# A change to a kernel

A Trainium2 kernel in raw Bass. Each change is traced through the code before it is run; then its result is given, and at the end why.

## The inputs

From the reference program:

~~~python
kernel_name = 'mk_flamingo_gated_d4_seqx_r8_97fbf6'
~~~

The reference program's inputs, by name, type and shape:

~~~text
x: float32 [2, 512, 128]
ctx_1024: float32 [2, 77, 128]
mask_1x1xSxS2_bk1: bool [1, 1, 512, 77]
mask_BxSx1_ik1: int32 [2, 512, 1]
g_xattn: float32 [4]
g_ffn: float32 [4]
L0_xattn_Wq: float32 [128, 128]
L0_xattn_Wk: float32 [128, 128]
L0_xattn_Wv: float32 [128, 128]
L0_xattn_Wp: float32 [128, 128]
L0_xattn_bp: float32 [128]
L0_xattn_lq1: float32 [4]
L0_xattn_lk1: float32 [4]
L0_xattn_lq2: float32 [4]
L0_xattn_lk2: float32 [4]
L0_xattn_subln_w: float32 [8]
L0_ffn_router_w: float32 [128, 8]
L0_ffn_w1: float32 [8, 128, 512]
L0_ffn_w2: float32 [8, 512, 128]
L1_xattn_Wq: float32 [128, 128]
L1_xattn_bq: float32 [128]
L1_xattn_Wk: float32 [128, 128]
L1_xattn_bk: float32 [128]
L1_xattn_Wv: float32 [128, 128]
L1_xattn_bv: float32 [128]
L1_xattn_Wo: float32 [128, 128]
L1_xattn_bo: float32 [128]
L1_ffn_W_r: float32 [128, 128]
L1_ffn_W_k: float32 [128, 128]
L1_ffn_W_v: float32 [128, 128]
L1_ffn_mu_r: float32 [128]
L1_ffn_mu_k: float32 [128]
L2_xattn_Wq: float32 [128, 128]
L2_xattn_bq: float32 [128]
L2_xattn_Wk: float32 [128, 128]
L2_xattn_bk: float32 [128]
L2_xattn_Wv: float32 [128, 128]
L2_xattn_bv: float32 [128]
L2_xattn_Wo: float32 [128, 128]
L2_xattn_bo: float32 [128]
L2_ffn_router_w: float32 [8, 128]
L2_ffn_router_bias: float32 [8]
L2_ffn_sw1: float32 [128, 256]
L2_ffn_sw3: float32 [128, 256]
L2_ffn_sw2: float32 [256, 128]
L2_ffn_ew1: float32 [8, 128, 128]
L2_ffn_ew2: float32 [8, 128, 128]
L3_xattn_Wq: float32 [128, 128]
L3_xattn_bq: float32 [128]
L3_xattn_Wk: float32 [128, 128]
L3_xattn_bk: float32 [128]
L3_xattn_Wv: float32 [128, 128]
L3_xattn_bv: float32 [128]
L3_xattn_Wo: float32 [128, 128]
L3_xattn_bo: float32 [128]
L3_ffn_mosa_router_w: float32 [128, 8]
L3_ffn_mosa_wqkv: float32 [128, 8, 192]
L3_ffn_mosa_wo: float32 [512, 128]
L3_ffn_dense_wqkv: float32 [128, 8, 192]
L3_ffn_dense_wo: float32 [512, 128]
~~~

## The kernel

This version passes the check below. Parts that the changes do not touch are left out, as marked.

~~~python
from contextlib import ExitStack
import numpy as np
import concourse.bass as bass
from concourse import mybir
F32 = mybir.dt.float32
I32 = mybir.dt.int32
U8 = mybir.dt.uint8
ALU = mybir.AluOpType
ACT = mybir.ActivationFunctionType
AX = mybir.AxisListType
D = 128
B = 2
# ... lines 13 to 24 left out
ATTN = [dict(layer=0, nsub=4, nh=8, scale=0.5),
        dict(layer=2, nsub=2, nh=8, scale=8 ** -0.5),
        dict(layer=3, nsub=2, nh=4, scale=128 ** -0.5)]
# ... lines 28 to 103 left out
FIRST = dict(query=8, q_placed=8, scores=16, max=16, max_turned=8, added=8, turned_scores=48, exps=48, weighed=8,
# ... lines 105 to 185 left out
def build(nc, A, out):
    with ExitStack() as ctx:
        sems = {}
        def S(name):
            if name not in sems:
                sems[name] = ctx.enter_context(nc.semaphore(name))
            return sems[name]
        def sb(name, shape, dt=F32):
            return ctx.enter_context(nc.sbuf_tensor(name, shape, dt))
        PS = ctx.enter_context(nc.psum_tensor("PS", [128, 8, 512], F32))
# ... lines 196 to 384 left out
        def _(pe):
# ... lines 386 to 409 left out
            def context(a, w, vbias):
                c = ATTN[a]
                nsub, chunks = c["nsub"], c["chunks"]
# ... lines 413 to 415 left out
                for s in range(nsub):
# ... lines 417 to 429 left out
            def attention0():
# ... lines 431 to 499 left out
                pe.wait_ge(S("ln_h_1"), 1)
                NU = 4 * B
                scores(0, 0)
                pe.wait_ge(S("l0_k_built"), 8)
                query(1, 4)
                query(2, 5)
                pe.wait_ge(S("l0_v_placed"), 1)
                query(3, 6)
                query(4, 7)
                query(5, 3)
                scores(0, 1)
                pe.wait_ge(S("st_q_placed"), 2)
                query(6, 4)
                pe.wait_ge(S("st_q_placed"), 3)
                query(7, 5)
                pe.wait_ge(S("st_q_placed"), 5)
                turn_max(0)
                scores(1, 0)
                for u in range(NU):
                    pe.wait_ge(S("st_added"), u + 1)
                    if u == 0:
                        pe.wait_ge(S("st_q_placed"), 2 * 4)
                    turned_scores(u, 0)
                    if u + 1 < NU:
                        scores(u + 1, 1)
                    if u > 0:
                        weigh(u - 1, 1)
                        pe.wait_ge(S("st_taken"), u - 1)
                    if u == 7:
                        turn(0)
                    turned_scores(u, 1)
                    if u == 7:
                        project(0)
                    if u + 1 < NU:
                        turn_max(u + 1)
                    if u + 2 < NU:
                        scores(u + 2, 0)
                    if u > 0:
                        pe.wait_ge(S("st_o_placed"), u)
                    weigh(u, 0)
                    if u > 0:
                        if u + 1 < NU:
                            pe.wait_ge(S("st_added"), u + 2)
                        else:
                            pe.wait_ge(S("st_y_placed"), 1)
                        turn_sums(u - 1)
                weigh(NU - 1, 1)
                keep_clock(2, 512)
                pe.wait_ge(S("st_taken"), NU - 1)
                turn_sums(NU - 1)
                ln_centre(1, 0)
                keep_clock(2, 512)
                ln_variance(1, 0)
                mm(PS[:, 2, 0:1], C("center"), V("bp")).then_inc(S("l0_keys"), 1)
                join_x(1, 1)
                keep_clock(3, 512)
                turn(1)
                pe.wait_ge(S("centred"), CENTRED["first"])
                project(1)
                ln_variance(1, 1)
            def query2(b, n, bank):
                pe.wait_ge(S(f"ln_h_{b}"), 5)
                mm(PS[:, bank, :], WIDE[1][:, 0, n * 128:(n + 1) * 128], h[b]).then_inc(S("at_query"), 1)
            def scores2(u, tiles):
                c = ATTN[1]
                b, n = divmod(u, 2)
                if n == 0 and tiles[0] == 0:
                    pe.wait_ge(S("at_k_built"), 2 * (b + 1))
                    pe.wait_ge(S("at_q_placed"), 2 * (b + 1))
                if u + tiles[0] > 0:
                    pe.wait_ge(S("at_left"), TB * u + tiles[0])
                width = c["rows"] // 4
                for t in tiles:
                    for g in range(4):
                        strip = slice(32 * g, 32 * g + 32)
                        last = mm(PS[:, g, (t - tiles[0]) * width:(t - tiles[0]) * width + width],
                                  QA[strip, u, t * 128:(t + 1) * 128], KA[1][strip, b, n, :])
                last.then_inc(S("at_scores"), 1)
            def attention(a, i, w):
                c = ATTN[a]
                nsub, nh = c["nsub"], c["nh"]
                chunks = c["chunks"]
                s_ = lambda n: S("at_" + n)
# ... lines 583 to 588 stand in the diff
                            pe.wait_ge(s_(name), count)
                        elif j == 2 and u == 3:
                            pe.wait_ge(s_("y_placed"), 1)
                    turned = lambda j, t: nc.tensor.transpose(
                        PS[0:chunks[j][1], TURNED_BANK[a][j], t * 128:(t + 1) * 128],
                        WQS[u % 2][:, t, chunks[j][0]:chunks[j][0] + chunks[j][1]], ident)
                    pe.wait_ge(s_("exps"), TB * u + 3)
                    for j in js:
                        for t in range(3):
                            turned(j, t)
                    pe.wait_ge(s_("exps"), TB * u + 4)
                    for j in js:
                        turned(j, 3).then_inc(s_("turned_keys"), 1)
                def weigh(u, j):
                    b, s = units[u]
                    m = chunks[j][1]
                    name, count = copied(a, u, j)
                    pe.wait_ge(s_(name), count)
                    if j == 0 and u > 0:
                        pe.wait_ge(s_("o_taken"), u)
                    width = 64 + nh
                    for t in range(TB):
                        last = mm(PS[:, 6, t * width:(t + 1) * width], WK[a][j][0:m, t * 128:(t + 1) * 128],
                                  VA[a][0:m, b, s % 2, j, :], start=(j == 0 and t == 0), stop=(j == len(chunks) - 1))
                    if j == len(chunks) - 1:
                        last.then_inc(s_("weighed"), 1)
                def turn(b):
                    pe.wait_ge(s_("o_taken"), nsub * (b + 1))
                    if b == 1:
                        pe.wait_ge(s_("y_placed"), 1)
                    for t in range(TB):
                        last = nc.tensor.transpose(PS[:, 7, t * 128:(t + 1) * 128], OT[:, b, 0, t * 128:(t + 1) * 128],
                                                   ident)
                    last.then_inc(s_("turned"), 1)
                def project(b):
                    pe.wait_ge(s_("att_done"), b + 1)
                    if b == 1:
                        join_att(i + 1, 1)
                    mm(PS[:, 7, :], w[:, 3, :], att[:, b, :]).then_inc(s_("projected"), 1)
                def ending(b):
                    yield lambda: turn(b)
                    yield lambda: project(b)
                todo = []
                def step():
                    if todo:
                        todo.pop(0)()
                for u in range(len(units)):
                    more = u + 1 < len(units)
                    if more:
# ... lines 638 to 652 stand in the diff
                    if not more:
# ... lines 654 to 659 stand in the diff
                    if units[u][0] == 1 and u + 1 < len(units):
                        step()
                ln_variance(i + 1, 0)
                step()
                join_x(i + 1, 1)
                step()
            def attention3():
                def query(u, bank):
                    b, s = divmod(u, 2)
                    if s == 0:
                        pe.wait_ge(S(f"ln_h_{b}"), 7)
                    mm(PS[:, bank, :], WIDE[2][:, 0, s * 128:(s + 1) * 128], h[b]).then_inc(S("st_query"), 1)
                def scores(u, half):
                    b, s = divmod(u, 2)
                    pe.wait_ge(S("st_q_placed"), FIRST["q_placed"] + u + 1)
                    if u or half:
                        pe.wait_ge(S("st_max"), FIRST["max"] + 2 * u + half)
                    for t in (2 * half, 2 * half + 1):
                        for z in range(2):
                            rows = slice(64 * z, 64 * z + 64)
                            last = mm(PS[:, ROW_BANKS[z], t % 2 * 154:t % 2 * 154 + 154], QA[rows, u, t * 128:(t + 1) * 128],
                                      KD3[rows, b, s, :])
                    last.then_inc(S("st_scores"), 1)
                def turn_max(u):
                    pe.wait_ge(S("st_max"), FIRST["max"] + 2 * u + 2)
                    for t in range(TB):
                        last = nc.tensor.transpose(PS[:, MAX_BANK, t * 128:(t + 1) * 128], mxn3[:, t, :], ident)
                    last.then_inc(S("st_max_turned"), 1)
                def turned_scores(u):
                    b, s = divmod(u, 2)
                    pe.wait_ge(S("st_added"), FIRST["added"] + u + 1)
                    if u:
                        pe.wait_ge(S("st_exps"), FIRST["exps"] + 2 * u)
                    else:
                        pe.wait_ge(S("st_q_placed"), FIRST["q_placed"] + NU3)
                    for g in range(4):
                        rows = slice(32 * g, 32 * g + 32)
                        last = mm(PS[0:SK, KEY_BANKS[g], :], KA[2][rows, b, s, :], QA[rows, u, :])
                    last.then_inc(S("st_turned_scores"), 1)
                def weigh(u):
                    b, s = divmod(u, 2)
                    pe.wait_ge(S("st_exps"), FIRST["exps"] + 2 * u + 2)
                    if u:
                        pe.wait_ge(S("st_taken"), FIRST["taken"] + u)
                    for g in range(4):
                        last = mm(PS[32 * g:32 * g + 32, SUM_BANK, :], va3[:, b, 4 * s + g, :], PX[u % 2][0:SK, g, :])
                    last.then_inc(S("st_weighed"), 1)
                def turn_sums(u):
                    pe.wait_ge(S("st_o_placed"), FIRST["o_placed"] + u + 1)
                    for t in range(TB):
                        last = nc.tensor.transpose(PS[:, SUM_BANK, t * 128:(t + 1) * 128], oT3[:, t * 128:(t + 1) * 128], ident)
                    last.then_inc(S("st_turned_sums"), 1)
                layernorm(6)
                pe.wait_ge(S("at_k_placed"), 2)
                query(0, 4)
                query(1, 7)
                pe.wait_ge(S("l3_set"), 2 + 5)
                pe.wait_ge(S("pool_set"), POOL_SET["last"])
                pe.wait_ge(S("l3_set"), 2 + 5 + 1)
                pe.wait_ge(S("ln_h_1"), 7)
                scores(0, 0)
                query(2, 6)
                scores(0, 1)
                query(3, SUM_BANK)
                turn_max(0)
                scores(1, 0)
                for u in range(NU3):
                    if u == 3:
                        turn3(0)
                    turned_scores(u)
                    if u + 1 < NU3:
                        scores(u + 1, 1)
                    if u == 3:
                        pe.wait_ge(S("st_att_done"), FIRST["att_done"] + 1)
                        join_att(7, 0)
                    if u > 0:
                        turn_sums(u - 1)
                    if u + 1 < NU3:
                        turn_max(u + 1)
                    if u + 2 < NU3:
# ... lines 740 to 842 left out
            def between():
# ... lines 844 to 892 left out
                query2(0, 0, 4)
                query2(0, 1, 5)
# ... lines 895 to 901 left out
            def experts():
# ... lines 903 to 941 left out
                pe.wait_ge(S("ln_h_1"), 6)
# ... lines 943 to 952 left out
            def final_layer():
# ... lines 954 to 992 left out
                def turn(n):
                    pe.wait_ge(S("d_exps"), 2 * tiles_done(n))
                    if n == 0:
                        pe.wait_ge(S("ln_h_1"), 8)
# ... lines 997 to 1148 left out
                pe.wait_ge(S("ln_h_1"), 8)
# ... lines 1150 to 1158 left out
                    turn(n - 1)
                    filler(fill(n, 1))
                    if n == NS - 1:
                        last_sparse()
                    if n > 1:
                        weigh(n - 2)
                    filler(fill(n, 2))
                    if n % 3 == 1 and n // 3 + 2 < PAIRS:
                        prepare(n // 3 + 2)
                last_dense(0, 1, 2)
                weigh(NS - 1)
                filler(("spread", PAIRS - 1))
                last_dense(3)
            attention0()
            moe()
            between()
            attention(1, 4, wa2)
            experts()
            attention3()
            final_layer()
        @block.scalar
        def _(act):
            A_ = nc.scalar.activation
            link = Chain(act, "act_own")
            def ln_squares(i, b):
                act.wait_ge(S(f"ln_centered_{b}"), i + 1)
                at = CENTRED_BIAS.get((i, b))
                plus = {} if at is None else dict(bias=small[:, at:at + 1])
                A_(sq[:, b, :], PS[:, centre_bank(i, b), :], ACT.Square, **plus).then_inc(S(f"ln_sq_{b}"), 1)
            def ln_root(i, b):
                act.wait_ge(S(f"ln_var_{b}"), i + 1)
                link(A_(xc[:, b, :], PS[:, spread_bank(i, b), :], ACT.Ln, bias=C("eps")))
                A_(xc[:, b, :], xc[:, b, :], ACT.Exp, scale=-0.5).then_inc(S(f"ln_rstd_{b}"), 1)
            def norm(i, b):
                ln_squares(i, b)
                ln_root(i, b)
            def layernorm(i):
                for b in range(B):
                    ln_squares(i, b)
                for b in range(B):
                    ln_root(i, b)
            def bias(name, s):
                at = COLS[name][0] - COLS["bq2"][0] + s
                return padded[:, at:at + 1]
            def context(a, kbias, kfunc, obias):
                nsub = ATTN[a]["nsub"]
                s_ = lambda n: S("at_" + n)
                act.wait_ge(s_("keys"), before(a, "keys") + 1)
                act.wait_ge(S("bias_padded"), 16 * 4)
                A_(small[:, 11 + a:12 + a], PS[:, KBANK[a], 400:401], ACT.Identity, bias=V(obias))
                for s in range(nsub):
                    src = PS[:, KBANK[a], s * 154:s * 154 + 154]
                    dst = (kT if a == 1 else KA3)[:, s, :]
                    last = A_(dst, src, kfunc, bias=bias(kbias, s))
                last.then_inc(s_("k_placed"), 1)
            def place2(b, n, bank):
                act.wait_ge(S("at_query"), 2 * b + n + 1)
                A_(QA[:, 2 * b + n, :], PS[:, bank, :], ACT.Identity, bias=bias("bq2", n)).then_inc(S("at_q_placed"), 1)
            def weights2(u, t):
                act.wait_ge(S("at_pool_diffs"), TB * u + t + 1)
                tile = WQS[u % 2][:, t, :]
                A_(tile, tile, ACT.Exp, scale=ATTN[1]["scale"]).then_inc(S("at_exps"), 1)
            def attention(a, i):
                c = ATTN[a]
                nsub = c["nsub"]
                s_ = lambda n: S("at_" + n)
                units = [(b, s) for b in range(B) for s in range(nsub)]
                chunks = c["chunks"]
                def project(b):
                    act.wait_ge(s_("projected"), b + 1)
                    A_(yb[:, b, :], PS[:, 7, :], ACT.Identity, bias=small[:, 11 + a:12 + a]).then_inc(s_("y_placed"), 1)
                todo = []
                def step():
                    if todo:
                        todo.pop(0)()
                nothing = lambda: None
                def copy(u, j):
                    m = chunks[j][1]
                    act.wait_ge(s_("turned_keys"), u * len(chunks) + j + 1)
                    nc.scalar.copy(WK[a][j][0:m, :], PS[0:m, TURNED_BANK[a][j], :]).then_inc(s_("by_act"), 1)
# ... lines 1239 to 1255 stand in the diff
                        todo += [lambda b=b: project(b)]
                    if b == 1 and u + 1 < len(units):
                        step()
                norm(i + 1, 0)
                ln_squares(i + 1, 1)
                while todo:
                    step()
            def attention3():
                def place(u, bank):
                    act.wait_ge(S("st_query"), FIRST["query"] + u + 1)
                    A_(QA[:, u, :], PS[:, bank, :], ACT.Identity, bias=bias("bq3", u % 2)).then_inc(S("st_q_placed"), 1)
                def weights(u):
                    act.wait_ge(S("st_turned_scores"), FIRST["turned_scores"] + u + 1)
                    for g in (0, 2):
                        A_(PX[u % 2][0:SK, g:g + 2, :], PS[0:SK, KEY_BANKS[g]:KEY_BANKS[g] + 2, :], ACT.Exp,
                           scale=ATTN[2]["scale"]).then_inc(S("st_exps"), 1)
                        if u == 3 and g == 0:
                            ln_squares(7, 0)
                def sums(u):
                    act.wait_ge(S("st_weighed"), FIRST["weighed"] + u + 1)
                    nc.scalar.copy(oT3, PS[:, SUM_BANK, :]).then_inc(S("st_o_placed"), 1)
                layernorm(6)
                for u, bank in enumerate((4, 7, 6, SUM_BANK)):
                    place(u, bank)
                for u in range(NU3):
                    weights(u)
                    if u == 3:
                        ln_root(7, 0)
                    sums(u)
            def attention0():
                def place(u, bank):
                    act.wait_ge(S("st_query"), u + 1)
                    nc.scalar.copy(QA0[:, u, :], PS[0:WIDE0, bank, :]).then_inc(S("st_q_placed"), 1)
                def weights(u, c):
                    for g in range(NG):
                        m = chunk0(g, c)[1]
                        act.wait_ge(S("st_turned_scores"), 6 * u + 3 * c + g + 1)
                        A_(P0[3 * c + g][0:m, :], PS[0:m, 3 + g, :], ACT.Exp, scale=0.5).then_inc(S("st_exps"), 1)
                def root(b):
                    act.wait_ge(S("l0_rms_summed"), b + 1)
                    link(A_(rms[:, b, :], rms[:, b, :], ACT.Ln, scale=1.0 / 8.0, bias=C("eps")))
                    A_(rmsr[:, b, :, :], rms[:, b, :].rearrange("p (t n) -> p t n", t=TB), ACT.Exp,
                       scale=-0.5).then_inc(S("l0_rms_r"), 1)
                def project(b):
                    act.wait_ge(S("st_projected"), b + 1)
                    A_(yb[:, b, :], PS[:, 7, :], ACT.Identity, bias=V("bp")).then_inc(S("st_y_placed"), 1)
                for b in range(B):
                    ln_squares(0, b)
                arrived(act, "cols")
                A_(tg[:], V("g"), ACT.Tanh).then_inc(S("gates"), 1)
                act.preload_act_table_set(ROOTS)
                for b in range(B):
                    ln_root(0, b)
                act.wait_ge(S("lam_dots"), 2)
                A_(small[:, 2:4], small[:, 0:2], ACT.Exp).then_inc(S("gates"), 1)
                for u, bank in enumerate((7, 4, 5, 6, 7, 3, 4, 5)):
                    place(u, bank)
                def sums(u):
                    act.wait_ge(S("st_weighed"), u + 1)
                    nc.scalar.copy(oT, PS[0:WIDE0, 6, :]).then_inc(S("st_o_placed"), 1)
                for u in range(4 * B):
                    weights(u, 0)
                    if u == 6:
                        root(0)
                    if u > 0:
                        sums(u - 1)
                    weights(u, 1)
                    if u == 7:
                        project(0)
                sums(4 * B - 1)
                norm(1, 0)
                root(1)
                ln_squares(1, 1)
                project(1)
            def moe():
                ln_root(1, 1)
                for b in range(B):
                    act.wait_ge(S("moe_logits"), b + 1)
                    nc.scalar.copy(htok[:, b * TB:(b + 1) * TB, :],
                                   PS[:, 4 + b, :].rearrange("p (t f) -> p t f", t=TB)).then_inc(S("moe_htok"), 1)
# ... lines 1336 to 1357 left out
            def between():
# ... lines 1359 to 1384 left out
                place2(0, 0, 4)
                place2(0, 1, 5)
# ... lines 1387 to 1515 left out
        def _(dve):
# ... lines 1517 to 1576 left out
            def attention(a, i, layer):
                c = ATTN[a]
                nsub, nh = c["nsub"], c["nh"]
                chunks = c["chunks"]
                s_ = lambda n: S("at_" + n)
                units = [(b, s) for b in range(B) for s in range(nsub)]
# ... lines 1583 to 1606 left out
                for u, (b, s) in enumerate(units):
# ... lines 1608 to 1616 left out
                    if s == nsub - 1:
# ... lines 1618 to 2141 left out
        def _(pool):
# ... lines 2143 to 2150 left out
            def build(b):
                if b == 0:
                    pool.wait_ge(S("at_k_placed"), 1)
                for s in range(ATTN[1]["nsub"]):
# ... lines 2155 to 2166 left out
            def differences():
                for u in range(B * ATTN[1]["nsub"]):
# ... lines 2169 to 2318 left out
~~~

## The check

Each version is built for the chip and then run in the instruction-level simulator with its race detector on. The run must end, and the outputs must be finite and agree with the reference within bounds. A version can fail by a data race, a semaphore race, a deadlock, NaN or inf, wrong values, a read of memory that it has not written, or a refusal by the build. The simulator fills memory that was never written with NaN and refuses most reads of bytes that still belong to an earlier tile. The race detector takes semaphore waits and drains, with what follows from them, as order. Queue order serves between TensorE's matmuls and transposes, except in the row-tile case below; on another engine it does not order a compute instruction's write after an earlier compute instruction's read, whatever the distance. It also counts as data races, when nothing orders them, two engines on one PSUM bank and 32-partition quadrant, reads included; two matmuls from different row tiles of one tiling mode into one bank and quadrant; and two Pool instructions in which different Q7 cores both read or both write the same 16 partitions, the cores being counted from each operand's start partition. A wait on an engine's compute instruction covers its earlier compute instructions. Most reads of SBUF or PSUM bytes last written under another tensor's name are refused, padding included.

## Change 1, to the kernel above

~~~diff
--- before.py
+++ after.py
@@ -583,6 +583,8 @@
                 units = [(b, s) for b in range(B) for s in range(nsub)]
                 pe.wait_ge(S("pool_set"), POOL_SET["ones"])
                 def turn_keys(u, *js):
+                    if u == 1 and js[0] == 0:
+                        pe.wait_ge(s_("q_placed"), nsub * B)
                     for j in js:
                         if j >= 3:
                             name, count = copied(a, u, j - 2)
@@ -638,15 +640,15 @@
                         scores2(u + 1, (0, 1))
                     if u == 0:
                         turn_keys(u, 0, 1)
-                        query2(1, 0, 6)
-                        query2(1, 1, 7)
-                        pe.wait_ge(s_("q_placed"), nsub * B)
+                        pe.wait_ge(S("ln_h_1"), 5)
                         turn_keys(u, 2)
                     else:
                         turn_keys(u, 0, 1, 2)
                     turn_keys(u, 3)
                     weigh(u, 0)
                     turn_keys(u, 4)
+                    if u == 0:
+                        query2(1, 0, 4)
                     weigh(u, 1)
                     if more:
                         scores2(u + 1, (2, 3))
@@ -654,6 +656,9 @@
                         ln_centre(i + 1, 0)
                     for j in range(2, len(chunks)):
                         weigh(u, j)
+                        if u == 0 and j == 2:
+                            pe.wait_ge(s_("q_placed"), 3)
+                            query2(1, 1, 4)
                     step()
                     if units[u][1] == nsub - 1:
                         todo += ending(units[u][0])
@@ -1239,17 +1244,18 @@
                 for u, (b, s) in enumerate(units):
                     more = u + 1 < len(units)
                     copy(u, 1)
-                    if u == 0:
-                        place2(1, 0, 6)
-                        place2(1, 1, 7)
                     copy(u, 2)
                     if more:
                         weights2(u + 1, 0)
                     copy(u, 3)
                     copy(u, 4)
+                    if u == 0:
+                        place2(1, 0, 4)
                     if more:
                         for t in range(1, TB):
                             weights2(u + 1, t)
+                            if u == 0 and t == 1:
+                                place2(1, 1, 4)
                     step()
                     if s == nsub - 1:
                         todo += [nothing]
~~~

### Trace

1. The hunks in order.
- PE `turn_keys`: at u = 1 with first chunk 0, a new wait `at_q_placed >= nsub * B` = 4.
- PE main loop, u = 0: `query2(1, 0, 6)`, `query2(1, 1, 7)` and the wait for 4 leave; `ln_h_1 >= 5` enters; `query2(1, 0, 4)` comes after `turn_keys(0, 4)`.
- PE: after `weigh(0, 2)`, a wait `at_q_placed >= 3` and `query2(1, 1, 4)`.
- ACT: `place2(1, 0, 6)` and `place2(1, 1, 7)` leave the place after `copy(0, 1)`; `place2(1, 0, 4)` follows `copy(0, 4)`, and `place2(1, 1, 4)` follows `weights2(1, 1)`.
The bytes touched are PSUM banks 4, 6 and 7, QA[:, 2] and QA[:, 3]; the semaphores are at_query, at_q_placed and ln_h_1.

2. Counts. `query2` increments at_query in the order (0,0), (0,1), (1,0), (1,1), giving 1, 2, 3, 4. `place2(1, 0, 4)` waits `2 * b + n + 1` = 3 and `place2(1, 1, 4)` waits 4. Placements raise at_q_placed to 3 and then 4. The order on PE and on ACT is the same, so the pairings are right, and both pass bank 4.

3. Does the removed pair take an order from banks 6 and 7? Before, `query2(1, 0, 6)` was the first write there, guarded by `pe.wait_ge(S(f"ln_h_{b}"), 5)`. Now `turn_keys(0, 2)` and `weigh(0, 0)` are the first writers. The replacement `pe.wait_ge(S("ln_h_1"), 5)` stands before both, so the older readers of those banks are covered just as for the removed queries. The removed wait for 4 protected ACT's reads of the queries in banks 6 and 7, and those reads are gone.

4. Which chunk holds bank 4? TURNED_BANK is left out. The printed waits give its form: for j >= 3 the guard is `copied(a, u, j - 2)`, so chunk 3 shares with 1 and chunk 4 with 2. `elif j == 2 and u == 3` waits y_placed, which is ACT's read of bank 7, so chunks 2 and 4 fit bank 7. Scores take 0 to 3 and `weigh` takes 6. That leaves 4 and 5 for chunk 0 and for chunks 1 and 3. Which is which is not printed; the new waits fit chunk 0 in bank 4.

5. Is `query2(1, 0, 4)` safe against chunk 0's reader? Order on PE at u = 0: scores2(1, (0, 1)), turn_keys 0 and 1, ln_h_1, turn_keys 2, 3, `weigh(0, 0)`, turn_keys 4, the query. `weigh(0, 0)` begins with `copied(a, 0, 0)`, so chunk 0's copy out of its bank is complete before the query writes. With chunk 0 in bank 4 this closes. Were bank 4 that of chunks 1 and 3, chunk 3's transposes would still await `copy(0, 3)` and be overwritten, since the next guard, `weigh(0, 3)`, comes later. The printed lines do not show that assignment.

6. The second query into bank 4. ACT reads the first in `place2(1, 0, 4)`, which increments at_q_placed to 3. PE waits for 3 right before `query2(1, 1, 4)`. No write meets the read. ACT then reads the second and makes it 4. PE's next writer of bank 4 is `turn_keys(1, 0, 1, 2)`, and its new first line waits for 4. Even earlier, `scores2(2, ...)` at u = 1 waits `2 * (b + 1)` = 4. This closes twice.

7. Does anything else use bank 4 meanwhile? Between the queries stand `weigh(0, 1)`, scores2(1, (2, 3)) and `weigh(0, 2)`: banks 6, 0 to 3, and 6. `ln_centre` is under `not more`, so not at u = 0. `step()` finds an empty list at u = 0.

8. Does a query in the middle of the weigh group harm the accumulation? Bank 6 has start only at j = 0, t = 0 and stays open over j = 1 to 4. The Trainium skill's PSUM page says a first_mm clears the bits of the output's own bank in the quadrants written. The queries clear bank 4 only, so bank 6 keeps its partial sums.

9. Can the waits close a cycle? ACT at u = 0: copy 1, copy 2, weights2(1, 0), copy 3, copy 4, place2(1, 0), weights2(1, 1), place2(1, 1), weights2(1, 2), weights2(1, 3).
- copy 4 needs turned_keys 5, issued by PE before the query. PE's guard for it is copy 2, before weights2(1, 0).
- place2(1, 0) needs at_query 3. PE issues that query with no wait on ACT beyond copy 2.
- PE's wait for 3 needs ACT through place2(1, 0). That includes weights2(1, 0), whose `at_pool_diffs >= 5` rests on scores2(1, (0, 1)), issued at the head of u = 0. `weigh(0, 3)` needed ACT past this point already.
- weights2(1, 1) needs diffs 6, from the same scores call. place2(1, 1) needs at_query 4, issued after the wait for 3.

10. The wait for 4 at `scores2(2, ...)`: by then PE has issued all of weigh(0, ·), scores2(1, (2, 3)) and both queries, so any DVE work on unit 0's sums or unit 1's scores can go on. ACT reaches place2(1, 1) with diffs 6 only. DVE's and Pool's bodies are partly left out, but no printed request of theirs depends on q_placed. No cycle appears.

11. Data. QA[:, 2] and QA[:, 3] are first read by scores2(2) and scores2(3), behind at_q_placed 4. scores2(1) reads QA[:, 1], disjoint from the new writes. h[1] is read later by the queries; its next writer is the LayerNorm for the next layer, which follows the attention's unit 1 outputs that need these queries. Values and bias are unchanged. ACT reads fp32 PSUM and writes SBUF, both legal.

12. Weighing. No counted wait is off and no cycle is visible. The riskiest access is `query2(1, 0, 4)` over chunk 0's bank, closed by the `copied(a, 0, 0)` wait in `weigh(0, 0)`; afterwards at_q_placed 3 and 4 guard the bank. The one residue is the unprinted bank table. The forecast is a pass.

Verdict before the run: it passes the check (chance of passing: 84 in 100).

### Result

The version passed the check. It also gave the right result on a Trainium2 chip.

## Why change 1 passed

A near version failed with a data race:

~~~text
PsumBankConflict: PSUM bank conflict (core 0): PE WRITE(PS) and the earlier Activation READ(PS) both use PSUM bank 7, partitions 0-31, and nothing orders them: the earlier instruction is Activation instruction #138 and engine PE is only synchronized with Activation instructions through #137.
Prior Instruction I-2750 : ACT Activation wait:S[ln_var_1]>=5 out=[dt.float32@xc_set+512:[[1024, 128], [1, 512]]] in=[dt.float32@PS_set+3584:[[4096, 128], [1, 512]], dt.float32@cst_set+1337:[[1341, 128], [1, 1]], 1, 0] func=ActivationFunctionType.Ln  update:S[act_own]++1
[cut]
~~~

From that version to this one:

~~~diff
--- before.py
+++ after.py
@@ -639,5 +639,10 @@
                     if more:
                         scores2(u + 1, (0, 1))
-                    turn_keys(u, 0, 1, 2)
+                    if u == 0:
+                        turn_keys(u, 0, 1)
+                        pe.wait_ge(S("ln_h_1"), 5)
+                        turn_keys(u, 2)
+                    else:
+                        turn_keys(u, 0, 1, 2)
                     turn_keys(u, 3)
                     weigh(u, 0)
~~~

The easiest place to break is bank 7 at u = 0. Removing `query2(1, 0, 6)` and `query2(1, 1, 7)` also removes their `pe.wait_ge(S(f"ln_h_{b}"), 5)`, which stood before `turn_keys(u, 2)`. The replacement `pe.wait_ge(S("ln_h_1"), 5)` restores it at the same place.

The near version ran `turn_keys(u, 0, 1, 2)` without that wait. Its message names ACT's `Ln` with wait `ln_var_1>=5`, reading PS at element 3584 = 7 × 512. That is `ln_root(4, 1)` reading its spread bank. PE was synchronized only through Activation #137, one short of the read #138. The PE writer is not printed; it is likely `turn_keys(0, 2)`, since the added wait stands directly before it. `ln_h_1 >= 5` marks the finished normalisation for that layer and batch, so the read lies behind it. The rule, two engines on one bank and quadrant with nothing ordering them, comes from the message and the PSUM skill page.

The moved queries are guarded separately. `weigh(0, 0)` waits for chunk 0's copy before `query2(1, 0, 4)`. `at_q_placed >= 3` precedes `query2(1, 1, 4)`, and the count of 4 precedes unit 1's `turn_keys`. The at_query order 3, 4 matches ACT's two `place2` calls.

The trace in hindsight. The forecast was right. Step 3 decided it: it tied the lost `ln_h_1` wait to its replacement and to older readers of banks 6 and 7, though without naming the `Ln` read. Step 11 is false in "the attention's unit 1 outputs that need these queries": queries (1, 0) and (1, 1) fill QA[:, 2] and QA[:, 3], which units 2 and 3 read; unit 1 reads QA[:, 1]. Steps 4 and 5 rested on the left-out `TURNED_BANK` and inferred chunk 0 in bank 4. The pass settles that no conflict is reported there, which fits that guess, without printing the table. Steps 10 and 11 also leaned on left-out DVE and Pool lines; the finished run settles that no deadlock arises.

To carry over. When a PE instruction is moved later out of a sequence, list the waits it carried and check whether the next write into a shared PSUM bank still needs them, here against ACT's LayerNorm read of bank 7.
